# A change to a kernel

A Trainium2 kernel in raw Bass. Each change is traced through the code before it is run; then its result is given, and at the end why.

## The inputs

From the reference program:

~~~python
kernel_name = 'mk_xattn_ffn_d1_seqx_r4_6bf2ae'
~~~

The reference program's inputs, by name, type and shape:

~~~text
x: float32 [32, 256, 256]
fside_BxSxS_0: float32 [32, 256, 256]
ctx_1024: float32 [32, 256, 256]
mask_Bx16xSxS_bk1: bool [32, 16, 256, 256]
L0_xattn_Wq: float32 [1024, 256]
L0_xattn_bq: float32 [1024]
L0_xattn_Wk: float32 [1024, 256]
L0_xattn_bk: float32 [1024]
L0_xattn_Wgk: float32 [1024, 256]
L0_xattn_bgk: float32 [1024]
L0_xattn_Wv: float32 [1024, 256]
L0_xattn_bv: float32 [1024]
L0_xattn_Wgv: float32 [1024, 256]
L0_xattn_bgv: float32 [1024]
L0_xattn_Wo: float32 [256, 1024]
L0_xattn_bo: float32 [256]
L0_ffn_kernel: bfloat16 [256, 256]
L0_ffn_input_scale: float32 [1]
L0_ffn_kernel_scale: float32 [1]
L0_ffn_bias: bfloat16 [256]
~~~

## The kernel

This version passes the check below. Parts that the changes do not touch are left out, as marked.

~~~python
from contextlib import ExitStack
import concourse.bass as bass
from concourse import mybir
F32 = mybir.dt.float32
F32R = mybir.dt.float32r
BF16 = mybir.dt.bfloat16
U8 = mybir.dt.uint8
U32 = mybir.dt.uint32
ALU = mybir.AluOpType
ACT = mybir.ActivationFunctionType
AX_X = mybir.AxisListType.X
P = 128
B, S, D, H = 32, 256, 256, 16
DK = 64
NK = 2 * S
QT = S // P
DT = D // P
KT = NK // P
GH = 4
NG = H // GH
GW = GH * DK
RING = 4
SCORE_SCALE = -1.0 / DK ** 0.5
LN_EPS = 1e-5
MASK_ROWS = 2 * GH * QT
SCORE_LIMIT = 3.0e38
MASK_STEP = 2.0 ** 80
# ... lines 28 to 30 left out
PLACES = {
    (0, "A"): ("k0", 1), (0, "B"): ("q", 1), (1, "A"): ("wo0_prev", 0), (1, "B"): ("k1", 1),
    (2, "A"): ("wo1_prev", 0), (2, "B"): ("q", 2), (3, "A"): ("v0", 1), (3, "B"): ("k0", 2), (4, "A"): ("v1", 1),
    (5, "A"): ("v0", 2), (5, "B"): ("k1", 2), (6, "A"): ("v1", 2), (6, "B"): ("q", 3), (7, "A"): ("k0", 3),
    (7, "B"): ("xq_prev", 0), (8, "A"): ("k1", 3), (9, "A"): ("v0", 3), (9, "B"): ("v1", 3),
    (10, "A"): ("zt_next", 0), (10, "B"): ("ff_prev", 0), (11, "B"): ("q", 0),
    (12, "A"): ("k0", 0), (12, "B"): ("v0", 0), (13, "B"): ("k1", 0), (15, "A"): ("v1", 0),
}
SLOT_ORDER = [(h, place) for h in range(H) for place in "AB"]
PROLOGUE = [("zt_next", 0), ("q", 0), ("k0", 0), ("k1", 0), ("v0", 0), ("v1", 0)]
WO = ("wo0_prev", "wo1_prev")
PREV = WO + ("xq_prev", "ff_prev")
def chunks_of(first, last):
    def kept(place, chunk):
        kind, group = chunk
        if first and kind in PREV:
            return False
        own = kind in PREV or group > 0
        return own or not last
    return {place: PLACES[place] for place in SLOT_ORDER if place in PLACES and kept(place, PLACES[place])}
FIRST = list(chunks_of(True, False).values())
STEADY = list(chunks_of(False, False).values())
K_KINDS = ("k0", "k1")
V_KINDS = ("v0", "v1")
SPLIT = ("zt_next", "q") + K_KINDS
ALL_KINDS = SPLIT + V_KINDS + PREV
assert (H - 1, "B") not in PLACES
MISC_BANKS = 1
def banks_of(order):
    return {key: i % MISC_BANKS for i, key in enumerate(order)}
BANK = banks_of(PLACES[place] for place in SLOT_ORDER if place in PLACES)
EARLY_BANK = banks_of(PROLOGUE)
def counted(chunks, banks, kinds, bank):
    return sum(kind in kinds and bank in (None, banks[kind, n]) for kind, n in chunks)
def count_before(b, kinds, bank=None):
    head = counted(PROLOGUE, EARLY_BANK, kinds, bank)
    if isinstance(b, int) and b == 0:
        return head
    per = counted(STEADY, BANK, kinds, bank)
    return per * b + (head + counted(FIRST, BANK, kinds, bank) - per)
def early_before(kind):
    at = PROLOGUE.index((kind, 0))
    return counted(PROLOGUE[:at], EARLY_BANK, ALL_KINDS, EARLY_BANK[kind, 0])
LAST = list(chunks_of(False, True).values())
def tail_before(kind):
    ahead = [(k, 0) for k in PREV[:PREV.index(kind)]]
    bank = BANK[kind, 0]
    return count_before(B - 1, ALL_KINDS, bank) + counted(LAST + ahead, BANK, ALL_KINDS, bank)
AFTER_K1 = counted(STEADY[STEADY.index(("k1", 0)) + 1:], BANK, ALL_KINDS, BANK["k1", 0])
V_TURN = {chunk: i % 2 for i, chunk in enumerate(chunk for chunk in STEADY if chunk[0] in V_KINDS)}
class Chunks:
    def __init__(self, b, first=False, last=False):
        self.b, self.at = b, chunks_of(first, last)
        self.order = list(self.at)
    def before(self, place, kinds, bank=None):
        ahead = [self.at[p] for p in self.order[:self.order.index(place)]]
        return count_before(self.b, kinds, bank) + counted(ahead, BANK, kinds, bank)
    def fills_before(self, place):
        return self.before(place, ALL_KINDS, BANK[self.at[place]])
    def through(self, kind, group, kinds=None):
        place = next(p for p in self.order if self.at[p] == (kind, group))
        return (self.before(place, kinds) if kinds else self.fills_before(place)) + 1
def xattn_ffn_kernel(nc, x, side_t, ctx_t, mask, wq_t, bq, wk_t, bk, wgk_t, bgk, wv_t, bv, wgv_t, bgv,
                     wo_t, bo, ffn_w, s_in, s_k, ffn_bias, out):
    with ExitStack() as ctx:
        def sb(name, shape, dt):
            return ctx.enter_context(nc.sbuf_tensor(name, shape, dt))
        def psum(name, shape, dt=F32):
            return ctx.enter_context(nc.psum_tensor(name, shape, dt))
        def sem(name):
            return ctx.enter_context(nc.semaphore(name))
# ... lines 102 to 113 left out
        side_raw = sb("side_raw", [P, DT, S], F32)
        kv_hi = sb("kv_hi", [P, DT, NK], F32R)
        kv_lo = sb("kv_lo", [P, DT, NK], F32R)
        x_sb = sb("x_sb", [P, QT, D], F32)
        xbo = sb("xbo", [P, QT, D], F32)
# ... lines 119 to 124 left out
        z2 = sb("z2", [P, QT * D], BF16)
# ... lines 126 to 132 left out
        minus_half = sb("minus_half", [P, QT], F32)
        q_hi = sb("q_hi", [P, 2, GH // 2, S], F32R)
        q_lo = sb("q_lo", [P, 2, GH // 2, S], F32R)
        k_hi = sb("k_hi", [P, 2, GH // 2, NK], F32R)
        k_lo = sb("k_lo", [P, 2, GH // 2, NK], F32R)
        v_hl = sb("v_hl", [P, 2, KT, GH, 2 * DK], F32R)
        mask_sb = sb("mask_sb", [P, MASK_ROWS + 1, S], U8)
        v_out = sb("v_out", [P, 2, 512], F32)
        probs = sb("probs", [P, RING, QT, NK], F32)
        pt_hi = sb("pt_hi", [P, 2, KT, S], F32R)
        pt_lo = sb("pt_lo", [P, 2, KT, S], F32R)
        neg_max = sb("neg_max", [P, RING, QT], F32)
        sums = sb("sums", [P, RING, QT], F32)
        recips = sb("recips", [P, RING, QT], F32)
        o_lo = sb("o_lo", [DK, S], F32)
        o_first = sb("o_first", [DK, S], F32)
        ps_scores = psum("ps_scores", [P, 2, QT, NK])
        ps_pt = psum("ps_pt", [P, 2, 2, S])
        ps_o = psum("ps_o", [P, 512])
        ps_misc = psum("ps_misc", [P, MISC_BANKS, 512])
        w_loaded = {n: sem(f"w_loaded_{n}") for n in names}
        w_split = sem("w_split")
        w_hi_done = sem("w_hi_done")
        consts_loaded = sem("consts_loaded")
        wo_loaded = sem("wo_loaded")
        ident_zero = sem("ident_zero")
        ident_done = sem("ident_done")
        consts_done = sem("consts_done")
        prep_chain = sem("prep_chain")
        mask_loaded = [sem("mask_loaded0"), sem("mask_loaded1")]
        side_loaded = sem("side_loaded")
        ctx_loaded = sem("ctx_loaded")
        x_loaded = sem("x_loaded")
        out_stored = sem("out_stored")
        scores_done = sem("scores_done")
        pt_full = sem("pt_full")
        o_full = sem("o_full")
        misc_full = [sem(f"misc_full{i}") for i in range(MISC_BANKS)]
        misc_free = [sem(f"misc_free{i}") for i in range(MISC_BANKS)]
        hi_done = sem("hi_done")
        v_hi_done = sem("v_hi_done")
# ... lines 174 to 179 left out
        o_done = sem("o_done")
        min_done = sem("min_done")
        recip_done = sem("recip_done")
        norm_done = sem("norm_done")
# ... lines 184 to 201 left out
        CONSTS = 16 * 10
        W_SCALE = {"q": SCORE_SCALE / MASK_STEP}
        QUANT_STEPS = 5
# ... lines 205 to 210 left out
        def split_parts(kind, n):
            if kind == "zt_next":
                flat = "p t s -> p (t s)"
                return [(slice(0, 512), zt_hi[:].rearrange(flat), zt_lo[:].rearrange(flat), None)]
            halves = [slice(j * S, (j + 1) * S) for j in range(2)]
            if kind == "q":
                return [(half, q_hi[:, n % 2, j, :], q_lo[:, n % 2, j, :], qk_bias[:, 0, n * 2 + j:n * 2 + j + 1])
                        for j, half in enumerate(halves)]
            i = int(kind[1])
            p = n * 2 + i
            return [(half, k_hi[:, n % 2, i, half], k_lo[:, n % 2, i, half], qk_bias[:, 1 + j, p:p + 1])
                    for j, half in enumerate(halves)]
        block = ctx.enter_context(nc.Block())
        waits_passed = {e: sem(f"waits_passed_{e}") for e in ("sp", "pool", "dve")}
        def wait_apart(engine, name, semaphore, value):
            engine.wait_ge(semaphore, value)
            engine.sem_inc(waits_passed[name], 1)
        @block.sync
        def _(sp):
            def load_mask(b, n):
                if not (isinstance(b, int) and b == 0 and n < 2):
                    wait_apart(sp, "sp", min_done, QT * (H * b + GH * (n - 1)))
                src = one(mask, b).rearrange("o p n -> (o p) n")
                rows = mask_sb[:, n % 2 * GH * QT:(n % 2 + 1) * GH * QT, :].rearrange("p r s -> p (r s)")
                sp.dma_start(rows, src[:, n * GH * QT * S:(n + 1) * GH * QT * S]).then_inc(mask_loaded[n % 2], 16)
            def one(ap, b):
                return ap[b:b + 1] if isinstance(b, int) else ap[bass.ds(b, 1)]
            def load_x(b):
                sp.dma_start(x_sb[:], one(x, b).rearrange("o (t p) d -> p (o t) d", p=P)).then_inc(x_loaded, 16)
            def load_side(b):
                sp.dma_start(side_raw[:],
                             one(side_t, b).rearrange("o (t p) k -> p (o t) k", p=P)).then_inc(side_loaded, 16)
            def load_ctx(b):
                sp.dma_start(scr_b[:].rearrange("p (t k) -> p t k", t=DT),
                             one(ctx_t, b).rearrange("o (t p) k -> p (o t) k", p=P)).then_inc(ctx_loaded, 16)
            def load_weight(n):
                before = names.index(n) - len(stages)
                if before >= 0:
                    sp.wait_ge(w_split, before + 1)
                sp.dma_start(stage[n].rearrange("p (t n) -> p t n", t=DT),
                             w_src[n].rearrange("(t p) n -> p t n", p=P)).then_inc(w_loaded[n], 16)
            def load_const(dst, src):
                sp.dma_start(dst, src).then_inc(consts_loaded, 16)
            def row(src, width):
                return src.rearrange("(o n) -> o n", o=1).broadcast_to([P, width])
            load_x(0)
# ... lines 257 to 277 left out
            def store(b):
                wait_apart(sp, "sp", out_done, b + 1)
                sp.dma_start(one(out, b).rearrange("o (t p) d -> p (o t) d", p=P), y[:]).then_inc(out_stored, 16)
            def batch(b, first=False, last=False):
                for h in range(H):
                    if h == 0:
                        if not first:
                            load_mask(b, 1)
                        if not last:
                            wait_apart(sp, "sp", kv_split, 2 * (b + 1))
                            load_side(b + 1)
                    if h == 2:
                        load_mask(b, 2)
                    if h == 6 and not last:
                        wait_apart(sp, "sp", xbo_done, b + 1)
                        load_x(b + 1)
                    if h == 6:
                        load_mask(b, 3)
                    if h == 8:
                        if not last:
                            if not first:
                                wait_apart(sp, "sp", xq_done, b)
                            load_ctx(b + 1)
                    if h == 15 and not first:
                        store(b - 1)
                    if h == 10 and not last:
                        load_mask(b + 1, 0)
# ... lines 305 to 311 left out
        def _(pool):
# ... lines 313 to 317 left out
            def rstd_of(which, mv_ready, var_ready, rstd_ready, n):
                wait_apart(pool, "pool", mv_ready, QT * n)
                nc.gpsimd.tensor_scalar(var_eps[:, which, :], mv[:, which, :, 1], 1.0, LN_EPS,
                                        ALU.mult, ALU.add).then_inc(var_ready, 1)
                pool.wait_ge(var_ready, n)
                nc.gpsimd.tensor_tensor(rstd[:, which, :], var_eps[:, which, :], minus_half[:],
                                        ALU.pow).then_inc(rstd_ready, 1)
            def split_rows(n, part):
                loaded = (side_loaded, ctx_loaded)[part]
                raw = (side_raw[:], scr_b[:].rearrange("p (t k) -> p t k", t=DT))[part]
                keys = slice(part * S, (part + 1) * S)
                wait_apart(pool, "pool", loaded, 16 * n)
                nc.gpsimd.tensor_scalar(kv_hi[:, :, keys], raw, 1.0, 0.0, ALU.mult, ALU.add).then_inc(kvhi_done, 1)
                pool.wait_ge(kvhi_done, 2 * (n - 1) + part + 1)
                nc.gpsimd.tensor_tensor(kv_lo[:, :, keys], raw, kv_hi[:, :, keys].bitcast(F32),
                                        ALU.subtract).then_inc(kv_split, 1)
            def copy_x(b):
                pool.wait_ge(z_done, QT * (b + 1))
                for t in range(QT):
                    i = nc.gpsimd.tensor_tensor(xbo[:, t, :], x_sb[:, t, :], bo_rows[:], ALU.add)
                i.then_inc(xbo_done, 1)
            def split_values(kind, n, bank, copied, before):
                src = v_out[:, V_TURN[kind, n], :].rearrange("p (k d) -> p k d", d=DK)
                half = int(kind[1])
                v = v_hl[:, n % 2, 2 * half:2 * half + 2, :, :].rearrange("p k h d -> p (k h) d")
                hi, lo = v[:, :, 0:DK], v[:, :, DK:2 * DK]
                wait_apart(pool, "pool", misc_free[bank], copied)
                nc.gpsimd.tensor_scalar(hi, src, 1.0, 0.0, ALU.mult, ALU.add).then_inc(v_hi_done, 1)
                pool.wait_ge(v_hi_done, before + 1)
                nc.gpsimd.tensor_tensor(lo, src, hi.bitcast(F32), ALU.subtract).then_inc(v_ready, 1)
            def norm(h, g):
                wait_apart(pool, "pool", recip_done, g + 1)
                for t in range(QT):
                    p = probs[:, h % RING, t, :]
                    nc.gpsimd.tensor_scalar(p, p, recips[:, h % RING, t:t + 1], 1.0,
                                            ALU.mult, ALU.mult).then_inc(norm_done, 1)
            def scale_quant_in(b):
                wait_apart(pool, "pool", z2_done, QT * (b + 1))
                nc.gpsimd.tensor_scalar(scr_a[:], z2[:], rs_in_col, 1.0, ALU.mult, ALU.mult).then_inc(v_done, 1)
            def finish(b, ff_freed):
                pool.wait_ge(misc_free[BANK["ff_prev", 0]], ff_freed)
                for t in range(QT):
                    nc.gpsimd.tensor_tensor(f1[:, t, :], f1[:, t, :], fb_rows[:], ALU.add).then_inc(f2_done, 1)
                pool.wait_ge(f2_done, QT * (b + 1))
                nc.gpsimd.tensor_tensor(y[:], y[:], f1[:], ALU.add).then_inc(out_done, 1)
# ... lines 363 to 366 left out
            for j, kind in enumerate(V_KINDS):
                split_values(kind, 0, EARLY_BANK[kind, 0], early_before(kind) + 1, j)
            def batch(b, first=False, last=False):
                c = Chunks(b, first, last)
                def split_at(place):
                    if c.at.get(place, ("",))[0] in V_KINDS:
                        split_values(*c.at[place], BANK[c.at[place]], c.fills_before(place) + 1,
                                     c.before(place, V_KINDS))
                for h in range(H):
                    split_at((h - 1, "B"))
                    if h == 11 and not last:
                        pool.wait_ge(misc_full[BANK["v1", 3]], c.through("v1", 3))
                        split_rows(b + 2, 1)
                    if not (last and h == H - 1):
                        norm(h + 1, H * b + h + 1)
                    if h == 3 and not first:
                        rstd_of(0, mv_y, var_y, rstd_y, b)
                    split_at((h, "A"))
                    if h == 5:
                        copy_x(b)
                    if h == 4 and not first:
                        scale_quant_in(b - 1)
                    if h == 8 and not last:
                        rstd_of(1, mv_x, var_x, rstd_x, b + 2)
                    if h == 14 and not first:
                        finish(b - 1, c.through("ff_prev", 0))
                    if h == 10 and not last:
                        pool.wait_ge(misc_full[BANK["v0", 3]], c.through("v0", 3))
                        split_rows(b + 2, 0)
            norm(0, 0)
            batch(0, first=True)
            with pool.Fori(1, B - 1) as b:
                batch(b)
            batch(B - 1, last=True)
            rstd_of(0, mv_y, var_y, rstd_y, B)
            scale_quant_in(B - 1)
            finish(B - 1, tail_before("ff_prev") + 1)
        @block.tensor
        def _(pe):
            mm = nc.tensor.matmul
            def split_product(dst, a_hi, a_lo, b_hi, b_lo):
                n = 0
                for t in range(DT):
                    for a, c in ((a_hi, b_hi), (a_lo, b_hi), (a_hi, b_lo)):
                        n += 1
                        last = mm(dst, a(t), c(t), start=(n == 1), stop=(n == 3 * DT))
                return last
            def chunk(c, place):
                kind, n = c.at[place]
                if kind == "q" and n == 0:
                    pe.wait_ge(misc_free[BANK["zt_next", 0]], c.through("zt_next", 0))
                if kind == "k0" and n == 0:
                    pe.wait_ge(kv_split, 2 * (c.b + 2))
                if kind == "zt_next":
                    pe.wait_ge(z_done, QT * (c.b + 2))
                if kind in WO:
                    pe.wait_ge(o_done, H * c.b)
                if kind == "xq_prev":
                    pe.wait_ge(xq_done, c.b)
                bank = BANK[kind, n]
                pe.wait_ge(misc_free[bank], c.fills_before(place))
                run_chunk(kind, n, bank).then_inc(misc_full[bank], 1)
            def run_chunk(kind, n, bank):
                halves = [ps_misc[:, bank, j * S:(j + 1) * S] for j in range(2)]
                for j, dst in enumerate(halves):
                    if kind == "zt_next":
                        for q in range(QT):
                            last = nc.tensor.transpose(dst[:, q * P:(q + 1) * P],
                                                       scr_a[:, q * D + j * P:q * D + (j + 1) * P], ident[:])
                    elif kind == "q":
                        p = n * GH // 2 + j
                        cols = slice(p * P, (p + 1) * P)
                        last = split_product(dst, lambda t: w_hi["q"][:, t, cols], lambda t: w_lo["q"][:, t, cols],
                                             lambda t: zt_hi[:, t, :], lambda t: zt_lo[:, t, :])
                    elif kind in K_KINDS:
                        p = n * GH // 2 + int(kind[1])
                        w, cols, keys = ("k", "gk")[j], slice(p * P, (p + 1) * P), slice(j * S, (j + 1) * S)
                        last = split_product(dst, lambda t: w_hi[w][:, t, cols], lambda t: w_lo[w][:, t, cols],
                                             lambda t: kv_hi[:, t, keys], lambda t: kv_lo[:, t, keys])
                    elif kind in V_KINDS:
                        w, cols = ("v", "gv")[int(kind[1])], slice(n * GW, (n + 1) * GW)
                        at = (2 * int(kind[1]) + j) * P
                        keys = slice(at, at + P)
                        last = split_product(dst, lambda t: kv_hi[:, t, keys], lambda t: kv_lo[:, t, keys],
                                             lambda t: w_hi[w][:, t, cols], lambda t: w_lo[w][:, t, cols])
                    elif kind in WO and j == 0:
                        tile = slice(WO.index(kind) * P, (WO.index(kind) + 1) * P)
                        for p in range(H // 2):
                            last = mm(dst, o_t[:, p, tile], wo_sb[:, p, :], start=(p == 0), stop=(p == H // 2 - 1))
                    elif kind == "xq_prev" and j == 0:
                        bf = dst.bitcast(BF16)
                        for t in range(DT):
                            for q in range(QT):
                                last = nc.tensor.transpose(bf[:, t * S + q * P:t * S + (q + 1) * P],
                                                           xq[:, q * D + t * P:q * D + (t + 1) * P], ident_bf[:])
                    elif kind == "ff_prev":
                        for t in range(DT):
                            last = mm(dst, xq_t[:, t, j * P:(j + 1) * P], ffn_q[:, t, :],
                                      start=(t == 0), stop=(t == DT - 1))
                return last
            def burst(pair, g):
                r, a = pair // 2 % 2, pair % 2
                if not (isinstance(g, int) and g == 0):
                    pe.wait_ge(min_done, QT * g)
                for t in range(QT):
                    unit(r, a, t, lambda e: ps_scores[:, e, t, :])
            def unit(r, a, t, dst):
                rows = slice(t * P, (t + 1) * P)
                for n, (q, k) in enumerate(((q_hi, k_hi), (q_lo, k_hi), (q_hi, k_lo))):
                    for e in range(2):
                        own = slice(e * DK, (e + 1) * DK)
                        last = mm(dst(e), q[own, r, a, rows], k[own, r, a, :], start=(n == 0), stop=(n == 2))
                last.then_inc(scores_done, 1)
            def transposes(h, g, first=False):
                pe.wait_ge(norm_done, QT * (g + 1))
                for k in range(2):
                    if not first:
                        pe.wait_ge(ptlo_done, 2 * g - 1 + k)
                    for j in range(2):
                        for t in range(QT):
                            kt = 2 * k + j
                            last = nc.tensor.transpose(ps_pt[:, k, j, t * P:(t + 1) * P],
                                                       probs[:, h % RING, t, kt * P:(kt + 1) * P], ident[:])
                    last.then_inc(pt_full, 1)
            def outputs(h, g, first=False):
                pe.wait_ge(ptlo_done, 2 * (g + 1))
                if not first:
                    pe.wait_ge(o_done, g)
                n, i = h // GH, h % GH
                for kt in range(KT):
                    for pt in (pt_hi, pt_lo):
                        last = mm(ps_o[:, 0:S], v_hl[:, n % 2, kt, i, :], pt[:, h % 2, kt, :],
                                  start=(kt == 0 and pt is pt_hi), stop=(kt == KT - 1 and pt is pt_lo))
                last.then_inc(o_full, 1)
            pe.wait_ge(ident_done, 1)
            pe.wait_ge(z_done, QT)
            for kind, n in PROLOGUE:
                if kind != "zt_next":
                    pe.wait_ge(w_split, {"q": 1, "k0": 3, "k1": 3, "v0": 4, "v1": 5}[kind])
                if kind == "q":
                    pe.wait_ge(misc_free[EARLY_BANK["zt_next", 0]], 1)
                if kind == "k0":
                    pe.wait_ge(kv_split, 2)
                bank = EARLY_BANK[kind, n]
                if early_before(kind) > 0:
                    pe.wait_ge(misc_free[bank], early_before(kind))
                run_chunk(kind, n, bank).then_inc(misc_full[bank], 1)
            for kind in ("q", "k0"):
                pe.wait_ge(misc_free[EARLY_BANK[kind, 0]], early_before(kind) + 1)
            burst(0, 0)
            def batch(b, first=False, last=False):
                c = Chunks(b, first, last)
                def do(place):
                    if place in c.at:
                        chunk(c, place)
                for h in range(H):
                    g = H * b + h
                    ahead = h + 2
                    if h % 2 == 0 and not (last and ahead >= H):
                        nxt = ahead // GH % NG
                        if ahead % GH == 0:
                            for kind in ("q", "k0"):
                                pe.wait_ge(misc_free[BANK[kind, nxt]], c.through(kind, nxt))
                        elif nxt > 0:
                            pe.wait_ge(misc_free[BANK["k1", nxt]], c.through("k1", nxt))
                        elif first:
                            pe.wait_ge(misc_free[EARLY_BANK["k1", 0]], early_before("k1") + 1)
                        else:
                            bank = BANK["k1", 0]
                            pe.wait_ge(misc_free[bank], count_before(b, ALL_KINDS, bank) - AFTER_K1)
                        burst(ahead // 2 % (H // 2), g + 2)
                    do((h, "A"))
                    transposes(h, g, first and h == 0)
                    if not (first and h == 0):
                        if h == 1:
                            pe.wait_ge(v_ready, count_before(b, V_KINDS))
                        elif (h - 1) % GH == 0:
                            pe.wait_ge(v_ready, c.through("v1", (h - 1) // GH, V_KINDS))
                        outputs((h - 1) % H, g - 1, first and h == 1)
                    do((h, "B"))
            batch(0, first=True)
            with pe.Fori(1, B - 1) as b:
                batch(b)
            batch(B - 1, last=True)
            outputs(H - 1, H * B - 1)
            for kind in PREV:
                if kind in WO:
                    pe.wait_ge(o_done, H * B)
                if kind == "xq_prev":
                    pe.wait_ge(xq_done, B)
                bank = BANK[kind, 0]
                pe.wait_ge(misc_free[bank], tail_before(kind))
                run_chunk(kind, 0, bank).then_inc(misc_full[bank], 1)
        @block.scalar
        def _(act):
            def split_his(kind, n, bank, before):
                act.wait_ge(misc_full[bank], before + 1)
                for cols, hi, _, bias in split_parts(kind, n):
                    if bias is None:
                        last = nc.scalar.copy(hi, ps_misc[:, bank, cols])
                    else:
                        last = nc.scalar.activation(hi, ps_misc[:, bank, cols], ACT.Identity, bias=bias)
                last.then_inc(hi_done, 1)
            def chunk(kind, n, bank, before):
                if kind in SPLIT:
                    split_his(kind, n, bank, before)
                elif kind == "xq_prev":
                    act.wait_ge(misc_full[bank], before + 1)
                    nc.scalar.copy(xq_t[:].rearrange("p t s -> p (t s)"),
                                   ps_misc[:, bank, 0:S].bitcast(BF16)).then_inc(misc_free[bank], 1)
                elif kind == "ff_prev":
                    act.wait_ge(misc_full[bank], before + 1)
                    nc.scalar.activation(f1[:].rearrange("p t d -> p (t d)"), ps_misc[:, bank, :], ACT.Copy,
                                         scale=ss_col).then_inc(misc_free[bank], 1)
            def exps(h, g):
                for t in range(QT):
                    act.wait_ge(min_done, QT * g + t + 1)
                    p = probs[:, h % RING, t, :]
                    nc.scalar.activation(p, p, ACT.Exp, bias=neg_max[:, h % RING, t:t + 1], scale=-1.0,
                                         accum_out=sums[:, h % RING, t:t + 1]).then_inc(exp_done, 1)
            def pt_his(h, g, free=True):
                for k in range(2):
                    act.wait_ge(pt_full, 2 * g + k + 1)
                    if free and k == 0:
                        act.wait_ge(o_full, g - 1)
                    nc.scalar.copy(pt_hi[:, h % 2, 2 * k:2 * k + 2, :], ps_pt[:, k, :, :]).then_inc(pthi_done, 1)
            def o_los(g, first=False):
                act.wait_ge(o_full, g + 1)
                if not first:
                    act.wait_ge(o_done, g)
                nc.scalar.copy(o_lo[:], ps_o[DK:P, 0:S]).then_inc(olo_done, 1)
            def weight_hi(n):
                act.wait_ge(w_loaded[n], 16)
                nc.scalar.activation(w_hi[n][:].rearrange("p t n -> p (t n)"), stage[n], ACT.Copy,
                                     scale=W_SCALE.get(n, 1.0)).then_inc(w_hi_done, 1)
            hi_after = {"q": ("v",), "k0": ("gv",)}
            weight_hi("q")
            for i, (kind, n) in enumerate(PROLOGUE):
                if i == 1:
                    weight_hi("k")
                    weight_hi("gk")
                    act.wait_ge(consts_done, 1)
                chunk(kind, n, EARLY_BANK[kind, n], early_before(kind))
                for w in hi_after.get(kind, ()):
                    weight_hi(w)
            exps(0, 0)
            def batch(b, first=False, last=False):
                c = Chunks(b, first, last)
                def do(place):
                    if place in c.at:
                        chunk(*c.at[place], BANK[c.at[place]], c.fills_before(place))
                for h in range(H):
                    g = H * b + h
                    if not (last and h == H - 1):
                        exps((h + 1) % H, g + 1)
                    do((h, "A"))
                    pt_his(h, g, free=not (first and h < 2))
                    if not (first and h == 0):
                        o_los(g - 1, first and h == 1)
                    do((h, "B"))
            batch(0, first=True)
            with act.Fori(1, B - 1) as b:
                batch(b)
            batch(B - 1, last=True)
            o_los(H * B - 1)
            for kind in PREV:
                if kind not in WO:
                    chunk(kind, 0, BANK[kind, 0], tail_before(kind))
        @block.vector
        def _(dve):
            V = nc.vector
            def e4m3fn(v, t, dst, n, halves=(0, 1)):
                base = QUANT_STEPS * n - QUANT_STEPS
                def step(i, ins):
                    ins.then_inc(quant_chain, 1)
                    dve.wait_ge(quant_chain, base + i)
# ... lines 643 to 649 left out
                step(5, V.scalar_tensor_tensor(out=t, in0=v, scalar=E4_OVERFLOW, in1=v, op0=ALU.mult, op1=ALU.mult))
                return V.scalar_tensor_tensor(out=dst, in0=t, scalar=0.0, in1=v, op0=ALU.mult, op1=ALU.add)
            def split_los(kind, n, bank, before):
                wait_apart(dve, "dve", hi_done, before + 1)
                for cols, hi, lo, bias in split_parts(kind, n):
                    src = ps_misc[:, bank, cols]
                    if bias is None:
                        last = V.tensor_tensor(lo, src, hi.bitcast(F32), ALU.subtract)
                    else:
                        last = V.scalar_tensor_tensor(out=lo, in0=src, scalar=bias, in1=hi.bitcast(F32),
                                                      op0=ALU.add, op1=ALU.subtract)
                last.then_inc(misc_free[bank], 1)
            def moments(which, src, bn_ready, mv_ready, n):
                for t in range(QT):
                    V.bn_stats(stats[:, which, t, :], src[:, t, :]).then_inc(bn_ready, 1)
                for t in range(QT):
                    wait_apart(dve, "dve", bn_ready, QT * (n - 1) + t + 1)
                    V.bn_aggr(mv[:, which, t, :], stats[:, which, t, :]).then_inc(mv_ready, 1)
            def normalise(which, dst, src, done):
                for t in range(QT):
                    V.tensor_scalar(dst[:, t * D:(t + 1) * D], src[:, t, :], mv[:, which, t, 0:1],
                                    rstd[:, which, t:t + 1], ALU.subtract, ALU.mult).then_inc(done, 1)
            def copy_values(kind, n, bank, before, v_before):
                cols = slice(n * GW, (n + 1) * GW)
                dve.wait_ge(misc_full[bank], before + 1)
                if v_before is not None:
                    dve.wait_ge(v_ready, v_before - 1)
                half = int(kind[1])
                bias = v_bias[:, half:half + 1, cols].broadcast_to([P, 2, GW])
                V.tensor_tensor(v_out[:, V_TURN[kind, n], :].rearrange("p (k c) -> p k c", c=GW),
                                ps_misc[:, bank, :].rearrange("p (k c) -> p k c", c=GW), bias,
                                ALU.add).then_inc(misc_free[bank], 1)
            def chunk(kind, n, c, place):
                bank = BANK[kind, n]
                if kind in V_KINDS:
                    copy_values(kind, n, bank, c.fills_before(place), c.before(place, V_KINDS))
                elif kind in SPLIT:
                    split_los(kind, n, bank, c.before(place, SPLIT))
                elif kind in WO:
                    attended(kind, c.fills_before(place), c.b)
            def attended(kind, before, b):
                t, bank = WO.index(kind), BANK[kind, 0]
                dve.wait_ge(misc_full[bank], before + 1)
                dve.wait_ge(xbo_done, b)
                if t == 0 and not (isinstance(b, int) and b == 1):
                    dve.wait_ge(out_stored, 16 * (b - 1))
                V.tensor_tensor(y[:, t, :], ps_misc[:, bank, 0:D], xbo[:, t, :], ALU.add).then_inc(misc_free[bank], 1)
                if t == QT - 1:
                    dve.wait_ge(misc_free[bank], before + 1)
                    moments(0, y, bn_y, mv_y, b)
            def mins(h, g, free=True):
                n, i = h // GH, h % GH
                if free:
                    wait_apart(dve, "dve", pt_full, 2 * (g - RING + 1))
                for t in range(QT):
                    row = (n % 2 * GH + i) * QT + t
                    if h % 2 == 0:
                        wait_apart(dve, "dve", scores_done, g + t + 1)
                    s = ps_scores[:, h % 2, t, :].rearrange("p (k s) -> p k s", s=S)
                    p = probs[:, h % RING, t, :].rearrange("p (k s) -> p k s", s=S)
                    V.tensor_tensor_reduce(out=p, in0=s, in1=mask_sb[:, row::MASK_ROWS - row, :], scale=MASK_STEP,
                                           scalar=SCORE_LIMIT, op0=ALU.add, op1=ALU.min,
                                           accum_out=neg_max[:, h % RING, t:t + 1]).then_inc(min_done, 1)
            def recip(h, g):
                dve.wait_ge(exp_done, QT * (g + 1))
                V.reciprocal(recips[:, h % RING, :], sums[:, h % RING, :]).then_inc(recip_done, 1)
            def pt_los(h, g):
                for k in range(2):
                    dve.wait_ge(pthi_done, 2 * g + k + 1)
                    V.tensor_tensor(pt_lo[:, h % 2, 2 * k:2 * k + 2, :], ps_pt[:, k, :, :],
                                    pt_hi[:, h % 2, 2 * k:2 * k + 2, :].bitcast(F32),
                                    ALU.subtract).then_inc(ptlo_done, 1)
            def o_adds(h, g):
                dve.wait_ge(olo_done, g + 1)
                e = h % 2
                dst = o_first[:] if h == 0 else o_t[e * DK:(e + 1) * DK, h // 2, :]
                V.tensor_tensor(dst, ps_o[0:DK, 0:S], o_lo[:], ALU.add).then_inc(o_done, 1)
            V.memset(mask_sb[:, MASK_ROWS, :], 0).then_inc(mask_zeros, 1)
            dve.wait_ge(x_loaded, 16)
# ... lines 729 to 733 left out
            def weight_lo(i):
                n = names[i]
                hi = w_hi[n][:].rearrange("p t n -> p (t n)")
                dve.wait_ge(w_hi_done, i + 1)
                V.scalar_tensor_tensor(out=w_lo[n][:].rearrange("p t n -> p (t n)"), in0=stage[n],
                                       scalar=W_SCALE.get(n, 1.0), in1=hi.bitcast(F32),
                                       op0=ALU.mult, op1=ALU.subtract).then_inc(w_split, 1)
# ... lines 741 to 744 left out
            dve.wait_ge(consts_loaded, CONSTS)
            V.tensor_scalar(qk_bias[:, 0, :], qk_bias[:, 0, :], SCORE_SCALE / MASK_STEP, None,
                            ALU.mult).then_inc(prep_chain, 1)
            V.reciprocal(scales[:, 2:4], scales[:, 0:2])
            V.tensor_tensor(ss_col, s_in_col, s_k_col, ALU.mult).then_inc(consts_done, 1)
            dve.wait_ge(prep_chain, 1)
            split_los("q", 0, EARLY_BANK["q", 0], 1)
            weight_lo(3)
            split_los("k0", 0, EARLY_BANK["k0", 0], 2)
            weight_lo(4)
            split_los("k1", 0, EARLY_BANK["k1", 0], 3)
            copy_values("v0", 0, EARLY_BANK["v0", 0], early_before("v0"), None)
            copy_values("v1", 0, EARLY_BANK["v1", 0], early_before("v1"), None)
            dve.wait_ge(mask_zeros, 1)
            dve.wait_ge(mask_loaded[0], 16)
            mins(0, 0, free=False)
            mins(1, 1, free=False)
            recip(0, 0)
            def quantise_weights(half):
                v_w, t_w = scr_a[:], y[:].rearrange("p a b -> p (a b)")
                if half == 0:
                    dve.wait_ge(consts_done, 1)
                    V.tensor_scalar(v_w, xq[:], rs_k_col, None, ALU.mult).then_inc(prep_chain, 1)
                    dve.wait_ge(prep_chain, 2)
                e4m3fn(v_w, t_w, ffn_q[:].rearrange("p t n -> p (t n)"), 1, (half,))
            def quantise(b, half):
                if half == 0:
                    dve.wait_ge(v_done, b)
                last = e4m3fn(scr_a[:], scr_b[:], xq[:], b + 1, (half,))
                if half == 1:
                    last.then_inc(xq_done, 1)
            def normalise_y(b):
                dve.wait_ge(rstd_y, b)
                normalise(0, z2, y, z2_done)
            def batch(b, first=False, last=False):
                c = Chunks(b, first, last)
                def do(place):
                    if place in c.at:
                        chunk(*c.at[place], c, place)
                for h in range(H):
                    g = H * b + h
                    if not (last and h >= H - 2):
                        ahead = h + 2
                        if ahead % GH == 0:
                            nxt = ahead // GH % NG
                            dve.wait_ge(mask_loaded[nxt % 2], 16 * (2 * (b + ahead // H) + nxt // 2 + 1))
                        mins(ahead % H, g + 2, not (first and ahead < RING))
                    if not (last and h == H - 1):
                        recip((h + 1) % H, g + 1)
                    do((h, "A"))
                    if h == 9 and not last:
                        dve.wait_ge(rstd_x, b + 2)
                        normalise(1, scr_a, x_sb, z_done)
                    if h == 3:
                        dve.wait_ge(o_done, g - 2)
                        V.tensor_copy(o_t[0:DK, 0, :], o_first[:])
                    pt_los(h, g)
                    if not (first and h == 0):
                        o_adds((h - 1) % H, g - 1)
                    do((h, "B"))
                    if h == 3 and not first:
                        normalise_y(b)
                    if h in (4, 5) and first:
                        quantise_weights(h - 4)
                    if h in (5, 6) and not first:
                        quantise(b, h - 5)
                    if h == 7 and not last:
                        dve.wait_ge(x_loaded, 16 * (b + 2))
                        moments(1, x_sb, bn_x, mv_x, b + 2)
            batch(0, first=True)
            with dve.Fori(1, B - 1) as b:
                batch(b)
            batch(B - 1, last=True)
            o_adds(H - 1, H * B - 1)
            for kind in WO:
                attended(kind, tail_before(kind), B)
            normalise_y(B)
            quantise(B, 0)
            quantise(B, 1)
def kernel(**inputs):
# ... lines 825 to 830 left out
    def columns(name):
        return w[name].reshape(-1, P).T
# ... lines 833 to 842 left out
    arrays = {f"{k}_dram": np.ascontiguousarray(v) for k, v in arrays.items()}
    nc = bacc.Bacc("TRN2", target_bir_lowering=False, num_devices=1,
                   dynamic_dma_scratch_size=1024)
    args = [nc.dram_tensor(k, v.shape, mybir.dt.from_np(v.dtype), kind="ExternalInput").ap()
            for k, v in arrays.items()]
    args.append(nc.dram_tensor("out_dram", (B, S, D), F32, kind="ExternalOutput").ap())
# ... lines 849 to 852 left out
~~~

## The check

Each version is built for the chip and then run in the instruction-level simulator with its race detector on. The run must end, and the outputs must be finite and agree with the reference within bounds. A version can fail by a data race, a semaphore race, a deadlock, NaN or inf, wrong values, a read of memory that it has not written, or a refusal by the build. The simulator fills memory that was never written with NaN and refuses most reads of bytes that still belong to an earlier tile.

## Change 1, to the kernel above

~~~diff
--- before.py
+++ after.py
@@ -55,7 +55,7 @@
 SPLIT = ("zt_next", "q") + K_KINDS
 ALL_KINDS = SPLIT + V_KINDS + PREV
 assert (H - 1, "B") not in PLACES
-MISC_BANKS = 1
+MISC_BANKS = 2
 def banks_of(order):
     return {key: i % MISC_BANKS for i, key in enumerate(order)}
 BANK = banks_of(PLACES[place] for place in SLOT_ORDER if place in PLACES)
@@ -146,7 +146,7 @@
         recips = sb("recips", [P, RING, QT], F32)
         o_lo = sb("o_lo", [DK, S], F32)
         o_first = sb("o_first", [DK, S], F32)
-        ps_scores = psum("ps_scores", [P, 2, QT, NK])
+        ps_scores = psum("ps_scores", [P, 2, NK])
         ps_pt = psum("ps_pt", [P, 2, 2, S])
         ps_o = psum("ps_o", [P, 512])
         ps_misc = psum("ps_misc", [P, MISC_BANKS, 512])
@@ -423,6 +423,8 @@
                     pe.wait_ge(o_done, H * c.b)
                 if kind == "xq_prev":
                     pe.wait_ge(xq_done, c.b)
+                if kind == "ff_prev":
+                    pe.wait_ge(misc_free[BANK["xq_prev", 0]], c.through("xq_prev", 0))
                 bank = BANK[kind, n]
                 pe.wait_ge(misc_free[bank], c.fills_before(place))
                 run_chunk(kind, n, bank).then_inc(misc_full[bank], 1)
@@ -464,18 +466,15 @@
                             last = mm(dst, xq_t[:, t, j * P:(j + 1) * P], ffn_q[:, t, :],
                                       start=(t == 0), stop=(t == DT - 1))
                 return last
-            def burst(pair, g):
+            def unit(pair, t, g):
                 r, a = pair // 2 % 2, pair % 2
-                if not (isinstance(g, int) and g == 0):
-                    pe.wait_ge(min_done, QT * g)
-                for t in range(QT):
-                    unit(r, a, t, lambda e: ps_scores[:, e, t, :])
-            def unit(r, a, t, dst):
                 rows = slice(t * P, (t + 1) * P)
+                if not (isinstance(g, int) and g + t == 0):
+                    pe.wait_ge(min_done, 2 * (g + t))
                 for n, (q, k) in enumerate(((q_hi, k_hi), (q_lo, k_hi), (q_hi, k_lo))):
                     for e in range(2):
                         own = slice(e * DK, (e + 1) * DK)
-                        last = mm(dst(e), q[own, r, a, rows], k[own, r, a, :], start=(n == 0), stop=(n == 2))
+                        last = mm(ps_scores[:, e, :], q[own, r, a, rows], k[own, r, a, :], start=(n == 0), stop=(n == 2))
                 last.then_inc(scores_done, 1)
             def transposes(h, g, first=False):
                 pe.wait_ge(norm_done, QT * (g + 1))
@@ -513,7 +512,8 @@
                 run_chunk(kind, n, bank).then_inc(misc_full[bank], 1)
             for kind in ("q", "k0"):
                 pe.wait_ge(misc_free[EARLY_BANK[kind, 0]], early_before(kind) + 1)
-            burst(0, 0)
+            unit(0, 0, 0)
+            unit(0, 1, 0)
             def batch(b, first=False, last=False):
                 c = Chunks(b, first, last)
                 def do(place):
@@ -522,19 +522,19 @@
                 for h in range(H):
                     g = H * b + h
                     ahead = h + 2
-                    if h % 2 == 0 and not (last and ahead >= H):
+                    if not (last and ahead >= H):
                         nxt = ahead // GH % NG
                         if ahead % GH == 0:
                             for kind in ("q", "k0"):
                                 pe.wait_ge(misc_free[BANK[kind, nxt]], c.through(kind, nxt))
-                        elif nxt > 0:
+                        elif ahead % GH == 2 and nxt > 0:
                             pe.wait_ge(misc_free[BANK["k1", nxt]], c.through("k1", nxt))
-                        elif first:
+                        elif ahead % GH == 2 and first:
                             pe.wait_ge(misc_free[EARLY_BANK["k1", 0]], early_before("k1") + 1)
-                        else:
+                        elif ahead % GH == 2:
                             bank = BANK["k1", 0]
                             pe.wait_ge(misc_free[bank], count_before(b, ALL_KINDS, bank) - AFTER_K1)
-                        burst(ahead // 2 % (H // 2), g + 2)
+                        unit(ahead // 2 % (H // 2), h % 2, g + 2 - h % 2)
                     do((h, "A"))
                     transposes(h, g, first and h == 0)
                     if not (first and h == 0):
@@ -554,6 +554,8 @@
                     pe.wait_ge(o_done, H * B)
                 if kind == "xq_prev":
                     pe.wait_ge(xq_done, B)
+                if kind == "ff_prev":
+                    pe.wait_ge(misc_free[BANK["xq_prev", 0]], tail_before("xq_prev") + 1)
                 bank = BANK[kind, 0]
                 pe.wait_ge(misc_free[bank], tail_before(kind))
                 run_chunk(kind, 0, bank).then_inc(misc_full[bank], 1)
@@ -580,7 +582,7 @@
                                          scale=ss_col).then_inc(misc_free[bank], 1)
             def exps(h, g):
                 for t in range(QT):
-                    act.wait_ge(min_done, QT * g + t + 1)
+                    act.wait_ge(min_done, 2 * (g - h % 2 + t) + h % 2 + 1)
                     p = probs[:, h % RING, t, :]
                     nc.scalar.activation(p, p, ACT.Exp, bias=neg_max[:, h % RING, t:t + 1], scale=-1.0,
                                          accum_out=sums[:, h % RING, t:t + 1]).then_inc(exp_done, 1)
@@ -697,15 +699,14 @@
                 if t == QT - 1:
                     dve.wait_ge(misc_free[bank], before + 1)
                     moments(0, y, bn_y, mv_y, b)
-            def mins(h, g, free=True):
-                n, i = h // GH, h % GH
-                if free:
-                    wait_apart(dve, "dve", pt_full, 2 * (g - RING + 1))
-                for t in range(QT):
-                    row = (n % 2 * GH + i) * QT + t
-                    if h % 2 == 0:
-                        wait_apart(dve, "dve", scores_done, g + t + 1)
-                    s = ps_scores[:, h % 2, t, :].rearrange("p (k s) -> p k s", s=S)
+            def mins(pair, t, g, free=True):
+                if free and t == 0:
+                    wait_apart(dve, "dve", pt_full, 2 * (g + 2 - RING))
+                wait_apart(dve, "dve", scores_done, g + t + 1)
+                for e in range(2):
+                    h = 2 * pair + e
+                    row = (h // GH % 2 * GH + h % GH) * QT + t
+                    s = ps_scores[:, e, :].rearrange("p (k s) -> p k s", s=S)
                     p = probs[:, h % RING, t, :].rearrange("p (k s) -> p k s", s=S)
                     V.tensor_tensor_reduce(out=p, in0=s, in1=mask_sb[:, row::MASK_ROWS - row, :], scale=MASK_STEP,
                                            scalar=SCORE_LIMIT, op0=ALU.add, op1=ALU.min,
@@ -757,8 +758,8 @@
             copy_values("v1", 0, EARLY_BANK["v1", 0], early_before("v1"), None)
             dve.wait_ge(mask_zeros, 1)
             dve.wait_ge(mask_loaded[0], 16)
-            mins(0, 0, free=False)
-            mins(1, 1, free=False)
+            mins(0, 0, 0, free=False)
+            mins(0, 1, 0, free=False)
             recip(0, 0)
             def quantise_weights(half):
                 v_w, t_w = scr_a[:], y[:].rearrange("p a b -> p (a b)")
@@ -788,7 +789,7 @@
                         if ahead % GH == 0:
                             nxt = ahead // GH % NG
                             dve.wait_ge(mask_loaded[nxt % 2], 16 * (2 * (b + ahead // H) + nxt // 2 + 1))
-                        mins(ahead % H, g + 2, not (first and ahead < RING))
+                        mins(ahead % H // 2, h % 2, g + 2 - h % 2, not (first and ahead < RING))
                     if not (last and h == H - 1):
                         recip((h + 1) % H, g + 1)
                     do((h, "A"))
~~~

### Trace

1. Hunks in order.
 - `MISC_BANKS` goes from 1 to 2, touching `ps_misc`, `misc_full`, `misc_free` and every per-bank count.
 - `ps_scores` shrinks from `[P, 2, QT, NK]` to `[P, 2, NK]`.
 - `ff_prev` gains a wait on the bank of `xq_prev`.
 - `burst` is replaced by a per-t `unit` with its own `min_done` wait.
 - The PE prologue calls two units and the batch one unit per h; the k1 branches are restricted to `ahead % GH == 2`.
 - The PE tail gains the `ff_prev` wait.
 - `exps` counts `min_done` differently.
 - `mins` now loops over e for one t, and its calls change.

2. PSUM space. NK is 512 fp32, so one `[P, NK]` row is one 2 KiB bank. Scores take 2 banks, `ps_pt` 2, `ps_o` 1 and `ps_misc` 2: 7 of 8. Before it was 4+2+1+1 = 8. Space closes.

3. Bank map. The 25 chunks of `PLACES` alternate. Bank 0: k0_1, wo0, wo1, v0_1, v1_1, k1_2, q3, xq, v0_3, zt, q0, v0_0, v1_0. Bank 1: q1, k1_1, q2, k0_2, v0_2, v1_2, k0_3, k1_3, v1_3, ff, k0_0, k1_0. The odd 25 does not break the alternation's counts, because `BANK` is keyed by chunk and `counted` sums per bank. The prologue puts zt, k0, v0 in bank 0 and q, k1, v1 in bank 1, 3 fills each. In batch 0, k0_1 waits `misc_free[0] >= 3` and q1 waits `misc_free[1] >= 3`. In a steady trip the totals grow by 13 and 12.

4. Can two increments of one `misc_free` come out of order, since DVE and ACT both increment it? PE runs `pe.wait_ge(misc_free[bank], c.fills_before(place))` before each fill, so each bank has one outstanding fill and one release. The tail does the same through `tail_before`. Order per bank is strict.

5. Which chunk relied on the previous chunk's consumer being finished? q0 reads `zt_hi`/`zt_lo`: its explicit wait uses `through("zt_next", 0)`, and in the prologue `misc_free[0] >= 1`. ff reads `xq_t`: the new wait covers it, in the batch and, with `tail_before("xq_prev") + 1`, in the tail. Batch 0 drops both xq and ff, so `through` is not asked for a missing place there. The others read weights, `kv_hi`/`kv_lo` (guarded by `kv_split`) or `o_t` (guarded by `o_done`).

6. `attended` for wo1 waits only its own bank before `moments` reads both halves of y. Is wo0 in another bank? Steps 3's indices 2 and 4 both give bank 0, so `before + 1` includes wo0's release. It holds in the tail too.

7. `AFTER_K1` counts bank-1 chunks after k1_0 in STEADY: only v1_0 follows, in bank 0, so it is 0. Then `count_before(b, ALL_KINDS, 1)` is exactly through k1_0. At h=14, q0 and k0_0 are awaited in banks 0 and 1 separately.

8. Can ACT or DVE overwrite `q_hi` or `k_hi` under a unit now issued one step later? Pair 1's second unit runs at h=1; q2 is at (2,B) and k1_2 at (5,B). Pair 3's runs at h=5; q3 is at (6,B) and k1_3 at (8,A). Pair 5's at h=9; q0 at (11,B). Pair 7's at h=13; q1 at (0,B) of the next trip. Writers wait `misc_full` of a later PE chunk, and the Trainium skill's TensorE page says matmuls complete in program order. `v_hl` is safe by the same PE order: outputs(3) at h=4 precede v0_2 at (5,A).

9. Score banks. Number units u = G + t, with G the even base head. Unit u waits `min_done >= 2u`, meaning both e of units 0 to u-1 are done. u=1 waits 2; at h=0, u=2 waits 4; at h=1, u=3 waits 6; at h=15, pair is 17//2 % 8 = 0 and u = 16(b+1)+1. `mins` waits `scores_done >= u+1`; the increment is on the last matmul. The two e write separate banks from separate row halves, so the row-tile collision in the skill's PSUM page does not arise.

10. `exps`. DVE order in a pair is (t0,e0), (t0,e1), (t1,e0), (t1,e1), counts 2G+1 to 2G+4. Even head: 2G+1 and 2G+3. Odd head, g=G+1: 2G+2 and 2G+4. All match. `neg_max` and `probs` are written under the same slots.

11. `probs` reuse. At t=0 both slots of heads G and G+1 are written; prior users are G-4 and G-3. The wait is `pt_full >= 2(G-2)`, exactly through transposes of G-3. For G=4 it is 4, heads 0 and 1. t=1 follows on the same engine. In batch 0, G=2 uses slots 2 and 3, which no earlier head has used.

12. That wait is one head tighter: does it deadlock? DVE at even h needs transposes(h-1). PE at h-1 first needs unit h+1's `min_done >= 2(h+1)`, supplied by DVE at h-2, then for chunk (h-1,A) the earlier fills of its bank, released by step h-2, then `ptlo_done` of h-2. `norm(h-1)` is Pool's step h-2, needing the reciprocal from DVE step h-2. Of Pool's extra waits, z2 at h=4, `mv_x` at h=8 and `misc_full` at h=11 are met by DVE steps 3, 7 and PE step 9. No cycle. `recip(h+1)` needs both t of head h+1: for odd h they are finished by the `mins` just before it, for even h in step h-1.

13. Masks. `load_mask` waits for whole groups: 4 heads are 8 `min_done` counts either way. Group 1 is first read at h=2 after `mask_loaded`; both e of a pair share a group. `row` gives the same mask row as before.

14. v0_3's `misc_full` also follows k1_3 in PE order, so the reads of the kv half that `split_rows(b + 2, 0)` rewrites are over. Lines 741 to 744, where the prologue's zt low part presumably sits, are left out and carry no verdict.

15. Weighing: no fault found. The riskiest new access is the refill of the two score banks by unit u; `pe.wait_ge(min_done, 2 * (g + t))` closes it. Next is ff reading `xq_t`, closed by the added wait. The forecast is a pass.

Verdict before the run: it passes the check (chance of passing: 90 in 100).

### Result

The version passed the check. It also gave the right result on a Trainium2 chip.

## Why change 1 passed

A near version failed with a data race:

~~~text
RaceCondition: Single-core race (core 0)
WRITE(z2) without proper synchronization with prior op READ(z2) which is PE instruction #19837, but this WRITE is only synchronized with PE instructions through #19836.
Prior Instruction I-3161 :  PE Matmult wait:S[misc_free1]>=384 out=[dt.float32@ps_misc_set+512:[[1024, 128], [1, 256]]] in=[dt.bfloat16@ffn_q_set:[[512, 128], [1, 256]], dt.bfloat16@z2_set:[[512, 128], [1, 128]]] start_tensor_calc=True stop_tensor_calc=False tile_size=(128, 128) tile_position=(0, 0) 
[cut]
~~~

From that version to this one:

~~~diff
--- before.py
+++ after.py
@@ -424,4 +424,6 @@
                 if kind == "xq_prev":
                     pe.wait_ge(xq_done, c.b)
+                if kind == "ff_prev":
+                    pe.wait_ge(misc_free[BANK["xq_prev", 0]], c.through("xq_prev", 0))
                 bank = BANK[kind, n]
                 pe.wait_ge(misc_free[bank], c.fills_before(place))
@@ -553,4 +555,6 @@
                 if kind == "xq_prev":
                     pe.wait_ge(xq_done, B)
+                if kind == "ff_prev":
+                    pe.wait_ge(misc_free[BANK["xq_prev", 0]], tail_before("xq_prev") + 1)
                 bank = BANK[kind, 0]
                 pe.wait_ge(misc_free[bank], tail_before(kind))
~~~

The riskiest place is `ff_prev`, whose matmuls read `xq_t`, which ACT writes when it empties `xq_prev`. With one misc bank, `pe.wait_ge(misc_free[bank], ...)` for `ff_prev` also counted the release of `xq_prev`. With `MISC_BANKS = 2`, `xq_prev` has index 14 in `PLACES` order (bank 0) and `ff_prev` 19 (bank 1), so that direct cover is gone. In the batch an indirect one remains: ACT splits `k1` of group 3, at `(8, "A")`, after its copy into `xq_t`. DVE awaits that `hi_done` before the bank-1 release, which the wait of `ff_prev` at `(10, "B")` counts. In the tail `ff_prev` follows `xq_prev` at once and nothing else orders them. The added waits on `misc_free[BANK["xq_prev", 0]]` state the order in both places; the one in the tail is the one that the fault needed.

The near version lacks exactly these waits. Its message names a matmul reading `ffn_q` and `z2_set` under `misc_free1>=384`. This is the tail's `ff_prev`: `tail_before` gives 12·31 + 2 = 374, plus 10 bank-1 chunks of LAST, 384. The code gives this matmul the operands `xq_t` and `ffn_q`, and the message prints them as `z2_set` and `ffn_q_set`, so `xq_t` lies in the storage of `z2`; the declaration of `xq_t` is left out. The message as printed does not name the writer. In the printed code the only write to that storage that can still be open there is ACT's copy into `xq_t`, because `normalise_y(B)` comes before the `xq_done` that `xq_prev` awaits. Being synchronized only through #19836 fits its `misc_full` wait, which covers the transposes but not matmul #19837.

The deciding rule comes from the code and the message: a wait on one bank's semaphore does not by itself order what is released through the other. The near version on a chip: not run.

The trace in hindsight. The forecast was right. Step 5 decided it: it asked which chunk had relied on the previous chunk's consumer, and closed `ff_prev` with the added wait in both places. Step 3's map and the 13 and 12 per trip recount correctly, as do steps 7, 9, 10 and 12. One false statement, in step 5: "The others read weights, `kv_hi`/`kv_lo` (guarded by `kv_split`) or `o_t`". In fact `zt_next` reads `scr_a` under `z_done`, `xq_prev` reads `xq` under `xq_done`, and q1 to q3 read `zt_hi` and `zt_lo`; none of these breaks. Step 14 guesses at the left-out prologue lines and says so. The pass settles, for the simulator, the doubt about those lines, and the chip run gave the right result too.

To carry over. When one shared buffer with a single release count is split into several banks with separate counts, check each later chunk that reads what an earlier chunk's consumer wrote: if the two now lie in different banks, an explicit wait on the earlier chunk's bank must replace the order the shared count gave, unless another chain of waits still gives it.
